# A change to a kernel

A Trainium2 kernel in Tile for eight cores. Each change is traced through the code before it is run; then its result is given, and at the end why.

## The inputs

From the reference program:

~~~python
kernel_name = 'mk_cond_resid_d4_seqx_r4_1e3813'
~~~

The reference program's inputs, by name, type and shape, before any split over the cores:

~~~text
x: bfloat16 [16, 256, 256]
cond_1024: bfloat16 [16, 256]
L0_cond_Wx: bfloat16 [256, 256]
L0_cond_Wh: bfloat16 [256, 256]
L0_cond_b: bfloat16 [256]
L1_cond_Wx: bfloat16 [256, 1024]
L1_cond_Wh: bfloat16 [256, 1024]
L1_cond_b: bfloat16 [1024]
L2_cond_gate_w: bfloat16 [768, 4]
L2_cond_gate_b: bfloat16 [4]
L2_cond_time_w: bfloat16 [256, 8]
L2_cond_time_b: bfloat16 [8]
L2_cond_ew1: bfloat16 [4, 256, 1024]
L2_cond_eb1: bfloat16 [4, 1024]
L2_cond_ew2: bfloat16 [4, 1024, 256]
L2_cond_eb2: bfloat16 [4, 256]
L2_cond_sw1: bfloat16 [256, 1024]
L2_cond_sb1: bfloat16 [1024]
L2_cond_sw2: bfloat16 [1024, 256]
L2_cond_sb2: bfloat16 [256]
L3_cond_base_up: bfloat16 [256, 256]
L3_cond_base_down: bfloat16 [256, 256]
L3_cond_ln_gamma: bfloat16 [256]
L3_cond_ln_beta: bfloat16 [256]
L3_cond_W1: bfloat16 [256, 256]
L3_cond_bias1: bfloat16 [256]
L3_cond_W2: bfloat16 [256, 8192]
L3_cond_bias2: bfloat16 [8192]
~~~

## The kernel

This version passes the check below.

~~~python
import ml_dtypes
import numpy as np
from concourse import bass, mybir
from concourse.libnrt import PhysicalAddress, logical_to_physical_core_id
from concourse.replica_groups import get_dma_mask_from_physical
F32 = mybir.dt.float32
BF = mybir.dt.bfloat16
I32 = mybir.dt.int32
U32 = mybir.dt.uint32
ACT = mybir.ActivationFunctionType
ALU = mybir.AluOpType
AX = mybir.AxisListType
ET = mybir.EngineType
L = 8
C = 32
T = 256
TOL = 2.0 ** -6
def input_shard_spec():
    sh = ("core_a", "core_b", "hbm")
    return {"x": (sh, None, None), "cond_1024": (sh, None)}
def kernel(tc, ins, outs):
    nc = tc.nc
    out = outs[0]
    V, S, G, PE, SY = nc.vector, nc.scalar, nc.gpsimd, nc.tensor, nc.sync
    t_i = np.arange(T)
    head = (t_i < 85).astype(np.float32)
    wrist = ((t_i >= 85) & (t_i < 170)).astype(np.float32)
    prop = (t_i >= 170).astype(np.float32)
    aggm = np.stack([np.ones(T) / 256.0, (head + prop) / 171.0, (wrist + prop) / 171.0])
    cf = np.zeros((12, 1056), np.float32)
    cf[:, 0:256] = np.repeat(aggm, 4, axis=0)
    cf[:, 256:260] = np.tile(np.eye(4), (3, 1))
    cf[0:2, 260:516] = wrist[None]
    cf[0:2, 516:772] = head[None]
    cf[0, 772:900] = 1.0
    cf[1, 900:1028] = 1.0
    cf[0:8, 1028] = (0.5, 0.5, 1.0, 1.0, 0.5, 0.5, 0.5, 0.5)
    cf[0:2, 1029] = -0.5
    cf[0:2, 1030:1032] = np.eye(2)
    cbf = np.zeros((128, 1152), np.float32)
    cbf[:, 0:128] = np.eye(128)
    cbf[0:8, 128:640] = np.repeat(np.eye(8), 64, axis=1)
    cbf[:, 640:896] = wrist[None]
    cbf[:, 896:1152] = head[None]
    const_f = nc.inline_tensor(cf, name="const_f")
    const_b = nc.inline_tensor(cbf.astype(ml_dtypes.bfloat16), name="const_b")
    with (
        tc.sbuf_pool(name="w", bufs=1) as w,
        tc.sbuf_pool(name="wk", bufs=3) as wk,
        tc.sbuf_pool(name="hmp", bufs=6) as hmp,
        tc.psum_pool(name="ps", bufs=1) as psp,
    ):
        P = [psp.tile([128, 512], F32, name=f"P{i}") for i in range(8)]
        cb = w.tile([128, 1152], BF, name="cb")
        S.dma_start(out=cb[:, 0:128], in_=const_b[:, 0:128])
        xr = w.tile([128, 4, 256], BF, name="xr")
        xv = ins["x"].rearrange("b (h p) d -> p (b h) d", p=128)
        SY.dma_start(out=xr[:], in_=xv)
        rowa = w.tile([6, 128], BF, name="rowa")
        r1 = lambda nm: ins[nm].rearrange("(c p) -> c p", p=128)
        r2 = lambda nm: ins[nm].rearrange("e (c p) -> (e c) p", p=128)
        S.dma_start(out=rowa[0:2], in_=r1("L0_cond_b"))
        S.dma_start(out=rowa[2:6], in_=r2("cond_1024"))
        def wload(eng, nm, kc, n):
            t = w.tile([128, kc, n], BF, name=nm)
            eng.dma_start(out=t[:], in_=ins[nm].rearrange("(c p) n -> p c n", p=128))
            return t
        wx0 = wload(SY, "L0_cond_Wx", 2, 256)
        wh0 = wload(SY, "L0_cond_Wh", 2, 256)
        cst = w.tile([12, 1056], F32, name="cst")
        G.dma_start(out=cst[:], in_=const_f[:, :])
        condr = w.tile([2, 256], BF, name="condr")
        G.dma_start(out=condr[:], in_=ins["cond_1024"][:, :])
        rows = w.tile([56, 128], BF, name="rows")
        R_EB1, R_SB1, R_BI, R_GA, R_BE, R_EB2, R_SB2 = 0, 32, 40, 42, 44, 46, 54
        G.dma_start(out=rows[R_BI:R_BI + 2], in_=r1("L3_cond_bias1"))
        G.dma_start(out=rows[R_GA:R_GA + 2], in_=r1("L3_cond_ln_gamma"))
        G.dma_start(out=rows[R_BE:R_BE + 2], in_=r1("L3_cond_ln_beta"))
        G.dma_start(out=rows[R_EB1:R_EB1 + 32], in_=r2("L2_cond_eb1"))
        G.dma_start(out=rows[R_SB1:R_SB1 + 8], in_=r1("L2_cond_sb1"))
        G.dma_start(out=rows[R_EB2:R_EB2 + 8], in_=r2("L2_cond_eb2"))
        G.dma_start(out=rows[R_SB2:R_SB2 + 2], in_=r1("L2_cond_sb2"))
        w1 = wload(SY, "L3_cond_W1", 2, 256)
        S.dma_start(out=cb[:, 128:1152], in_=const_b[:, 128:1152])
        brow = w.tile([8, 128], BF, name="brow")
        b1v = r1("L1_cond_b")
        for d_, s_ in ((0, 0), (2, 6), (4, 2), (6, 4)):
            S.dma_start(out=brow[d_:d_ + 2], in_=b1v[s_:s_ + 2])
        wx1 = wload(SY, "L1_cond_Wx", 2, 1024)
        wh1 = wload(SY, "L1_cond_Wh", 2, 1024)
        gb = w.tile([2, 4], BF, name="gb")
        tb = w.tile([2, 8], BF, name="tb")
        for i in range(2):
            G.dma_start(out=gb[i:i + 1], in_=ins["L2_cond_gate_b"].rearrange("(o n) -> o n", o=1))
            G.dma_start(out=tb[i:i + 1], in_=ins["L2_cond_time_b"].rearrange("(o n) -> o n", o=1))
        bup = wload(SY, "L3_cond_base_up", 2, 256)
        bdn = wload(SY, "L3_cond_base_down", 2, 256)
        tw = wload(SY, "L2_cond_time_w", 2, 8)
        gw = w.tile([128, 2, 3, 4], BF, name="gw")
        for a in range(3):
            SY.dma_start(out=gw[:, :, a, :], in_=ins["L2_cond_gate_w"][a * 256:(a + 1) * 256, :].rearrange("(c p) e -> p c e", p=128))
        bi2 = w.tile([128, 8, 8], BF, name="bi2")
        SY.dma_start(out=bi2[:], in_=ins["L3_cond_bias2"].rearrange("(s p r) -> p s r", p=128, r=8))
        w2 = w.tile([128, 2, 8192], BF, name="w2")
        w2v = ins["L3_cond_W2"].rearrange("(c p) n -> p c n", p=128)
        for q in range(4):
            SY.dma_start(out=w2[:, :, q * 2048:(q + 1) * 2048], in_=w2v[:, :, q * 2048:(q + 1) * 2048])
        sw1 = wload(SY, "L2_cond_sw1", 2, 1024)
        sw2 = wload(SY, "L2_cond_sw2", 8, 256)
        ew1 = w.tile([128, 4 * 2048], BF, name="ew1")
        ew2 = w.tile([128, 4 * 2048], BF, name="ew2")
        for e in range(4):
            SY.dma_start(out=ew1[:, e * 2048:(e + 1) * 2048].rearrange("p (c n) -> p c n", c=2),
                         in_=ins["L2_cond_ew1"][e].rearrange("(c p) n -> p c n", p=128))
            SY.dma_start(out=ew2[:, e * 2048:(e + 1) * 2048].rearrange("p (c n) -> p c n", c=8),
                         in_=ins["L2_cond_ew2"][e].rearrange("(c p) n -> p c n", p=128))
        idb = cb[:, 0:128]
        ind8 = cb[0:8, 128:640]
        aggt = cst[:, 0:256]
        sel4 = cst[:, 256:260]
        selr = cst[0:2, 772:1028]
        every = w.tile([128, 7, 2, 512], BF, name="every")
        xT = w.tile([128, L, 2, 2, C], BF, name="xT")
        xw0 = w.tile([128, L, 2, 2, C], BF, name="xw0")
        H0 = w.tile([128, L + 1, 2, 2, C], BF, name="H0")
        x1T = w.tile([128, L, 2, 2, C], BF, name="x1T")
        xw1 = w.tile([128, L, 2, 8, C], BF, name="xw1")
        H1 = w.tile([128, L + 1, 2, 2, C], BF, name="H1")
        Dst = w.tile([128, 2, 2, C], F32, name="Dst")
        Dw = w.tile([128, 2, 2, C], F32, name="Dw")
        Dend = w.tile([128, 2, 2, C], F32, name="Dend")
        x2T = w.tile([128, 2, 2, T], BF, name="x2T")
        id2 = w.tile([128, 128], BF, name="id2")
        cola = w.tile([128, 6], F32, name="cola")
        cols = w.tile([128, 56], F32, name="cols")
        lb = w.tile([128, 8], F32, name="lb")
        cond_c = cola[:, 2:6].rearrange("p (b c) -> p c b", c=2)
        ORD = (0, 1, 6, 7, 2, 3, 4, 5)
        zt = w.tile([128, 512], BF, name="zt")
        dmy = w.tile([128, 1], F32, name="dmy")
        mu = w.tile([2, 1], F32, name="mu")
        cen = w.tile([2, 256], F32, name="cen")
        sq = w.tile([2, 256], F32, name="sq")
        var = w.tile([2, 1], F32, name="var")
        cT = w.tile([128, 2, 2], BF, name="cT")
        hT = w.tile([128, 2, 2], BF, name="hT")
        wpad = w.tile([128, 8, 2, 32], BF, name="wpad")
        wT = w.tile([64, 4, 256], BF, name="wT")
        wdn = w.tile([128, 2, 2, 256], BF, name="wdn")
        wup = w.tile([128, 2, 2, 256], BF, name="wup")
        sil = w.tile([128, 4], F32, name="sil")
        twf = w.tile([128, 2, 8], F32, name="twf")
        mod = w.tile([2, 8], F32, name="mod")
        def rnn_step(l, final, bank, keep=False):
            ps = P[bank][:, 0:128].rearrange("p (h n) -> p h n", h=2)
            PE.matmul(ps, lhsT=idb, rhs=xw0[:, l].rearrange("p h b k -> p (h b k)"), start=True, stop=False)
            for kc in range(2):
                for hc in range(2):
                    PE.matmul(ps[:, hc, :], lhsT=wh0[:, kc, hc * 128:(hc + 1) * 128],
                              rhs=H0[:, l, kc].rearrange("p b k -> p (b k)"), start=False, stop=hc + kc == 2)
            if l == L - 1 and not final:
                S.activation(H0[:, 0].rearrange("p h b k -> p (h b) k")[:, :, 1:C],
                             P[bank][:, 0:128].rearrange("p (h k) -> p h k", h=4)[:, :, 0:C - 1], ACT.Tanh)
            if l < L - 1 or final or keep:
                S.activation(H0[:, l + 1].rearrange("p h b k -> p (h b k)"), P[bank][:, 0:128], ACT.Tanh)
        def rnn_pre(l, b, bank):
            PE.matmul(P[bank][:, 0:64].rearrange("p (h k) -> p h k", h=2), lhsT=idb, rhs=xw0[:, l, :, b, :],
                      start=True, stop=False)
        def rnn_half(l, b, bank):
            ps = P[bank][:, 0:64].rearrange("p (h k) -> p h k", h=2)
            for kc in range(2):
                for hc in range(2):
                    PE.matmul(ps[:, hc, :], lhsT=wh0[:, kc, hc * 128:(hc + 1) * 128], rhs=H0[:, l, kc, b, :],
                              start=False, stop=hc + kc == 2)
            if l == L - 1:
                S.activation(H0[:, 0, :, b, 1:C], ps[:, :, 0:C - 1], ACT.Tanh)
            S.activation(H0[:, l + 1, :, b, :], ps, ACT.Tanh)
        def x1_add(l):
            G.tensor_tensor(x1T[:, l].rearrange("p h b k -> p (h b k)"), xT[:, l].rearrange("p h b k -> p (h b k)"),
                            H0[:, l + 1].rearrange("p h b k -> p (h b k)"), op=ALU.add)
        def lstm_in(l, g, bank=7):
            act = g == 1
            half = P[bank][:, g * 256:(g + 1) * 256]
            pj = half.rearrange("p (m n) -> p m n", m=4)
            if act:
                PE.matmul(half, lhsT=brow[:], rhs=ind8[:, 256:512], start=True, stop=False)
            for i in range(4):
                m = ORD[4 * g + i]
                for kc in range(2):
                    PE.matmul(pj[:, i, :], lhsT=wx1[:, kc, m * 128:(m + 1) * 128],
                              rhs=x1T[:, l, kc].rearrange("p b k -> p (b k)"),
                              start=not act and i + kc == 0, stop=i == 3 and kc == 1)
            src = half.rearrange("p (m b k) -> p m b k", m=4, b=2)
            dst = xw1[:, l, :, 4 * g:4 * g + 4, :].rearrange("p b m k -> p m b k")
            if act:
                for b in range(2):
                    S.activation(dst[:, :, b, :], src[:, :, b, :], ACT.Copy)
            else:
                for b in range(2):
                    V.tensor_tensor(dst[:, :, b, :], src[:, :, b, :],
                                    lb[:, 0:4].unsqueeze(2).to_broadcast([128, 4, C]), op=ALU.add)
        PARTS = ((2, 4, 6), (0, 0, 4), (4, 6, 8))
        def lstm_pre(l, b):
            for bk, m0, m1 in PARTS:
                PE.matmul(P[bk + b][:, 0:(m1 - m0) * C], lhsT=idb, rhs=xw1[:, l, b, m0:m1].rearrange("p m k -> p (m k)"),
                          start=True, stop=False)
        def lstm_step(l, b, src, final, prefix, middle, first=False):
            sg = wk.tile([128, 8, C], F32, name=f"sg{b}")
            t1 = wk.tile([128, 2, C], F32, name=f"t1{b}")
            t2 = wk.tile([128, 2, C], F32, name=f"t2{b}")
            th = wk.tile([128, 2, C], F32, name=f"th{b}")
            n = C - 1 if (l == L - 1 and not final) else C
            if l < L - 1:
                dst, hd = Dw[:, b], H1[:, l + 1, b]
            elif final:
                dst, hd = Dend[:, b], H1[:, L, b]
            else:
                dst, hd = Dst[:, b, :, 1:C], H1[:, 0, b, :, 1:C]
            def gate_act(bk, m0, m1):
                S.activation(sg[:, m0:m1].rearrange("p m k -> p (m k)"), P[bk + b][:, 0:(m1 - m0) * C], ACT.Tanh)
            if first:
                S.activation(sg[:], xw1[:, l, b], ACT.Tanh)
                V.scalar_tensor_tensor(dst, sg[:, 0:2, 0:n], 1.0, sg[:, 2:4, 0:n], op0=ALU.add, op1=ALU.mult)
            else:
                prefix()
                for bk, m0, m1 in PARTS:
                    for i in range(m0, m1):
                        m = ORD[i]
                        for kc in range(2):
                            PE.matmul(P[bk + b][:, (i - m0) * C:(i - m0 + 1) * C], lhsT=wh1[:, kc, m * 128:(m + 1) * 128],
                                      rhs=H1[:, l, b, kc, :], start=False, stop=i == m1 - 1 and kc == 1)
                gate_act(*PARTS[0])
                if middle:
                    middle[0]()
                V.scalar_tensor_tensor(t2[:, :, 0:n], sg[:, 4:6, 0:n], 1.0, src[:, b, :, 0:n], op0=ALU.add, op1=ALU.mult)
                gate_act(*PARTS[1])
                if middle:
                    middle[1]()
                gate_act(*PARTS[2])
                V.scalar_tensor_tensor(t1[:, :, 0:n], sg[:, 0:2, 0:n], 1.0, sg[:, 2:4, 0:n], op0=ALU.add, op1=ALU.mult)
                V.scalar_tensor_tensor(dst, t2[:, :, 0:n], 0.5, t1[:, :, 0:n], op0=ALU.mult, op1=ALU.add)
            def tail_a():
                S.activation(th[:, :, 0:n], dst, ACT.Tanh, scale=0.5)
            def tail_b():
                V.scalar_tensor_tensor(hd, sg[:, 6:8, 0:n], 1.0, th[:, :, 0:n], op0=ALU.add, op1=ALU.mult)
                if final:
                    V.scalar_tensor_tensor(x2T[:, :, b, :].rearrange("p c (k l) -> p l c k", l=L)[:, l], hd, 0.5,
                                           x1T[:, l, :, b, :], op0=ALU.mult, op1=ALU.add)
            return tail_a, tail_b
        def f_hidden(ic):
            ph = P[7][:, 68 + 2 * ic:70 + 2 * ic]
            for kc in range(2):
                PE.matmul(ph, lhsT=w1[:, kc, ic * 128:(ic + 1) * 128], rhs=cT[:, kc, :], start=kc == 0, stop=kc == 1)
            S.activation(hT[:, ic, :], ph, ACT.Gelu, bias=cols[:, R_BI + ic:R_BI + ic + 1])
        wp = P[6][:, 0:128].rearrange("p (s r b) -> p s r b", s=8, r=8)
        def f_w2(sc, r):
            for kc in range(2):
                PE.matmul(wp[:, sc, r, :], lhsT=w2[:, kc, sc * 1024 + r:(sc + 1) * 1024:8], rhs=hT[:, kc, :],
                          start=kc == 0, stop=kc == 1)
        def f_wpad(b):
            V.tensor_tensor(wpad[:, :, b, 0:8], wp[:, :, :, b], bi2[:], op=ALU.add)
        def f_wt(sg_):
            h_ = (sg_ % 2) * 256
            for dc in range(2):
                PE.matmul(P[7][0:64, h_ + dc * 128:h_ + (dc + 1) * 128], lhsT=wpad[:, 2 * sg_ + dc].rearrange("p b r -> p (b r)"),
                          rhs=idb, start=dc == 0, stop=dc == 1)
            V.tensor_copy(wT[:, sg_], P[7][0:64, h_:h_ + 256])
        def f_wdn(b, ch):
            rs, sl, pd = slice(b * 32, b * 32 + 8), slice(ch * 128, (ch + 1) * 128), P[6][:, 0:256]
            PE.matmul(pd, lhsT=wT[rs, 2, sl], rhs=wT[rs, 3, :], start=True, stop=False)
            PE.matmul(pd, lhsT=idb, rhs=bdn[:, ch, :], start=False, stop=True)
            V.tensor_copy(wdn[:, b, ch, :], pd)
        def f_wup(b, ch):
            rs, sl, pu = slice(b * 32, b * 32 + 8), slice(ch * 128, (ch + 1) * 128), P[7][:, 256:512]
            PE.matmul(pu, lhsT=wT[rs, 1, sl], rhs=wT[rs, 0, :], start=True, stop=False)
            for kc in range(2):
                PE.matmul(pu[:, kc * 128:(kc + 1) * 128], lhsT=bup[:, kc, sl], rhs=idb, start=False, stop=kc == 1)
            V.tensor_copy(wup[:, b, ch, :], pu)
        silv = sil[:].rearrange("p (b c) -> p c b", c=2)
        def f_mod():
            S.activation(sil[:], cola[:, 2:6], ACT.Tanh, scale=0.5)
            V.tensor_scalar(sil[:], sil[:], 1.0, 0.5, op0=ALU.add, op1=ALU.mult)
            V.tensor_tensor(sil[:], sil[:], cola[:, 2:6], op=ALU.mult)
            V.tensor_copy(twf[:], tw[:])
            for kc in range(2):
                PE.matmul(P[7][0:2, 0:8], lhsT=silv[:, kc, :], rhs=twf[:, kc, :], start=kc == 0, stop=kc == 1)
            V.tensor_tensor(mod[:], P[7][0:2, 0:8], tb[:], op=ALU.add)
            V.tensor_scalar(mod[:, 0:4], mod[:, 0:4], 1.0, None, op0=ALU.add)
        with tc.manual_schedule(engines={ET.PE, ET.Activation, ET.DVE, ET.Pool}):
            V.memset(zt[:], 0.0)
            V.memset(dmy[:], 0.0)
            V.memset(Dst[:], 0.0)
            V.memset(H0[:, 0, :, :, 1:C], 0.0)
            V.memset(wpad[:], 0.0)
            S.activation(dmy[:], dmy[:], ACT.Gelu)
            for i in range(6):
                PE.matmul(P[6][:], lhsT=zt[:, 0:128], rhs=zt[:], start=True, stop=True)
            for kc in range(2):
                for b in range(2):
                    pt = P[2 * kc + b]
                    for h in range(2):
                        PE.matmul(pt[:, h * 128:(h + 1) * 128], lhsT=xr[:, 2 * b + h, kc * 128:(kc + 1) * 128], rhs=idb,
                                  start=h == 0, stop=h == 1)
                    pv = pt[:, 0:256].rearrange("p (k l) -> p l k", l=L)
                    if b == 0:
                        V.tensor_copy(xT[:, :, kc, b, :], pv)
                    else:
                        S.activation(xT[:, :, kc, b, :], pv, ACT.Copy)
            PE.matmul(P[7][:, 0:6], lhsT=rowa[:], rhs=idb[0:6, 0:6], start=True, stop=True)
            V.tensor_copy(cola[:], P[7][:, 0:6])
            for q in range(2):
                lq = slice(4 * q, 4 * q + 4)
                pj = P[4 + q][:].rearrange("p (h l n) -> p h l n", h=2, l=4)
                for kc in range(2):
                    for hc in range(2):
                        PE.matmul(pj[:, hc], lhsT=wx0[:, kc, hc * 128:(hc + 1) * 128],
                                  rhs=xT[:, lq, kc, :, :].rearrange("p l b k -> p l (b k)"),
                                  start=kc + hc == 0, stop=kc + hc == 2)
                xq = xw0[:, lq].rearrange("p l h b k -> p h l (b k)")
                V.tensor_scalar(xq[:, 0], pj[:, 0], cola[:, 0:1], None, op0=ALU.add)
                S.activation(xq[:, 1], pj[:, 1], ACT.Identity, bias=cola[:, 1:2])
            V.tensor_copy(H0[:, 0, :, :, 0], cond_c)
            V.tensor_scalar(id2[:], idb, 2.0, None, op0=ALU.mult)
            S.activation(H0[:, 1].rearrange("p h b k -> p (h b k)"), xw0[:, 0].rearrange("p h b k -> p (h b k)"), ACT.Tanh)
            def p_mean():
                V.reduce_sum(mu[:], condr[:], axis=AX.X)
                V.tensor_scalar(mu[:], mu[:], 1.0 / 256, None, op0=ALU.mult)
                V.tensor_scalar(cen[:], condr[:], mu[:], None, op0=ALU.subtract)
                V.scalar_tensor_tensor(sq[:], cen[:], 1.0, cen[:], op0=ALU.mult, op1=ALU.mult, accum_out=var[:])
                V.tensor_scalar(var[:], var[:], 1.0 / 256, 1e-5, op0=ALU.mult, op1=ALU.add)
                G.tensor_tensor(var[:], var[:], cst[0:2, 1029:1030], op=ALU.pow)
            def p_lstm_w():
                for kc in range(2):
                    V.tensor_scalar(wx1[:, kc, 0:768], wx1[:, kc, 0:768], 0.5, None, op0=ALU.mult)
                V.tensor_scalar(brow[:], brow[:], cst[0:8, 1028:1029], None, op0=ALU.mult)
                PE.matmul(P[7][:, 72:80], lhsT=brow[:], rhs=idb[0:8, 0:8], start=True, stop=True)
                V.tensor_copy(lb[:], P[7][:, 72:80])
                V.tensor_scalar(H1[:, 0, :, :, 0], cond_c.rearrange("p c b -> p b c"), 2.0, None, op0=ALU.mult)
            def p_lstm_wh():
                for kc in range(2):
                    V.tensor_scalar(wh1[:, kc, 0:768], wh1[:, kc, 0:768], 0.25, None, op0=ALU.mult)
                    V.tensor_scalar(wh1[:, kc, 768:1024], wh1[:, kc, 768:1024], 0.5, None, op0=ALU.mult)
            def p_cols():
                PE.matmul(P[7][:, 8:64], lhsT=rows[:], rhs=idb[0:56, 0:56], start=True, stop=True)
                V.tensor_copy(cols[:], P[7][:, 8:64])
                V.tensor_scalar(cen[:], cen[:], var[:], None, op0=ALU.mult)
                for kc in range(2):
                    pc = P[7][:, 64 + 2 * kc:66 + 2 * kc]
                    PE.matmul(pc, lhsT=cen[:, kc * 128:(kc + 1) * 128], rhs=cst[0:2, 1030:1032], start=True, stop=True)
                    V.tensor_scalar(cT[:, kc, :], pc, cols[:, R_GA + kc:R_GA + kc + 1], cols[:, R_BE + kc:R_BE + kc + 1],
                                    op0=ALU.mult, op1=ALU.add)
            bank = lambda l, b: 2 * b + l % 2
            for b in range(2):
                rnn_pre(1, b, bank(1, b))
            p_mean()
            for l in range(1, L):
                for b in range(2):
                    rnn_half(l, b, bank(l, b))
                if l < L - 1:
                    for b in range(2):
                        rnn_pre(l + 1, b, bank(l + 1, b))
                if l >= 3:
                    x1_add(l)
                if l == 2:
                    p_lstm_w()
                if l == 3:
                    p_lstm_wh()
                if l >= 4:
                    lstm_in(l - 1, 0)
                    lstm_in(l - 1, 1)
            G.memset(every[:], 0.0)
            fillers = []
            def fill(n):
                for _ in range(min(n, len(fillers))):
                    fillers.pop(0)()
            f = lambda fn, *a: fillers.append(lambda: fn(*a))
            seq = [(0, l) for l in range(3, L)] + [(p, l) for p in range(1, 4) for l in range(L)]
            tail = None
            for n_, (p, l) in enumerate(seq):
                final = p == 3
                if n_ == 0:
                    f(rnn_step, 0, False, 6)
                    f(rnn_step, 1, False, 6)
                    f(lstm_in, 7, 0)
                    f(lstm_in, 7, 1)
                    for k in range(2, L):
                        f(rnn_step, k, False, 6)
                    for k in range(L):
                        f(lambda k=k: (rnn_step(k, True, 6), x1_add(k)))
                        if k > 0:
                            f(lstm_in, k - 1, 0)
                            f(lstm_in, k - 1, 1)
                    f(lstm_in, 7, 0)
                    f(lstm_in, 7, 1)
                    f(p_cols)
                    f(f_hidden, 0)
                    f(f_hidden, 1)
                    f(f_mod)
                    for sc in range(8):
                        for r in range(8):
                            f(f_w2, sc, r)
                    f(f_wpad, 0)
                    f(f_wpad, 1)
                    for k in range(4):
                        f(f_wt, k)
                    for b in range(2):
                        for ch in range(2):
                            f(f_wdn, b, ch)
                            f(f_wup, b, ch)
                nxt = seq[n_ + 1] if n_ + 1 < len(seq) else None
                for b in range(2):
                    new_tail = lstm_step(l, b, Dst if l == 0 else Dw, final, lambda: None, tail, first=n_ == 0)
                    if n_ == 0 and tail:
                        tail[0]()
                        tail[1]()
                    tail = new_tail
                    k = 2 if p < 2 else 3
                    fill(1)
                    o = seq[n_] if b == 0 else nxt
                    if o and not (b == 0 and n_ == 0):
                        lstm_pre(o[1], 1 - b)
                    fill(k - 1)
            tail[0]()
            tail[1]()
            fill(len(fillers))
        lg = w.tile([2, 8], F32, name="lg")
        V.memset(lg[:], -1e30)
        sml = {nm: w.tile([2, n], dt_, name=nm) for nm, n, dt_ in (
            ("tp", 8, F32), ("ti", 8, U32), ("tic", 2, I32), ("tif", 2, F32), ("ex", 4, F32), ("en", 4, F32),
            ("zz", 2, F32))}
        wsm = w.tile([2, 6], F32, name="wsm")
        wb = w.tile([128, 2, 6], F32, name="wb")
        gs = w.tile([12, 2], F32, name="gs")
        gj = w.tile([12, 512], F32, name="gj")
        wm = w.tile([128, 2, 2, T], F32, name="wm")
        eb = w.tile([128, 2, 2, 10], F32, name="eb")
        acc = [w.tile([128, 2, T], F32, name=f"acc{b}") for b in range(2)]
        x3T = w.tile([128, 2, 2, T], BF, name="x3T")
        def gate():
            for kc in range(2):
                PE.matmul(P[7][0:12, :], lhsT=gw[:, kc].rearrange("p a e -> p (a e)"),
                          rhs=x2T[:, kc].rearrange("p b t -> p (b t)"), start=kc == 0, stop=kc == 1)
            for b in range(2):
                V.scalar_tensor_tensor(gj[:, b * T:(b + 1) * T], P[7][0:12, b * T:(b + 1) * T], 1.0, aggt,
                                       op0=ALU.mult, op1=ALU.mult, accum_out=gs[:, b:b + 1])
            PE.matmul(P[7][0:2, 0:4], lhsT=gs[:], rhs=sel4, start=True, stop=True)
            V.tensor_tensor(lg[:, 0:4], P[7][0:2, 0:4], gb[:], op=ALU.add)
            V.tensor_tensor(lg[:, 0:4], lg[:, 0:4], mod[:, 0:4], op=ALU.mult)
            V.tensor_tensor(lg[:, 0:4], lg[:, 0:4], mod[:, 4:8], op=ALU.add)
            tp, ti, tic, tif = (sml[k] for k in ("tp", "ti", "tic", "tif"))
            ex, en, zz = (sml[k] for k in ("ex", "en", "zz"))
            wj = wsm[:, 0:2]
            V.max(tp[:], lg[:])
            V.max_index(ti[:], tp[:], lg[:])
            V.tensor_copy(tif[:], ti[:, 0:2])
            V.tensor_scalar(tif[:], tif[:], 3.0, None, op0=ALU.min)
            V.tensor_copy(tic[:], tif[:])
            V.tensor_scalar(ex[:], tp[:, 0:4], tp[:, 0:1], None, op0=ALU.subtract)
            S.activation(ex[:], ex[:], ACT.Tanh, scale=0.5)
            V.tensor_scalar(en[:], ex[:], -1.0, 1.0, op0=ALU.mult, op1=ALU.add)
            V.reciprocal(en[:], en[:])
            V.scalar_tensor_tensor(ex[:], ex[:], 1.0, en[:], op0=ALU.add, op1=ALU.mult, accum_out=zz[:, 0:1])
            V.tensor_tensor(zz[:, 1:2], ex[:, 0:1], ex[:, 1:2], op=ALU.add)
            V.scalar_tensor_tensor(zz[:, 1:2], zz[:, 0:1], 1e-8, zz[:, 1:2], op0=ALU.mult, op1=ALU.add)
            V.reciprocal(zz[:, 1:2], zz[:, 1:2])
            V.tensor_scalar(wj, ex[:, 0:2], zz[:, 1:2], None, op0=ALU.mult)
            for q, ei in ((2, 1.0), (4, 2.0)):
                V.scalar_tensor_tensor(wsm[:, q:q + 2], tif[:], ei, wj, op0=ALU.is_equal, op1=ALU.mult)
        def choose():
            why = "max_index of 4 finite logits among 8, clamped to 3 before the load"
            pev = {}
            for b in range(2):
                for j in range(2):
                    v = nc.values_load(sml["tic"][b:b + 1, j:j + 1], engines=[ET.PE, ET.DVE], min_val=0, max_val=3,
                                       skip_runtime_bounds_check_because=why)
                    pev[b, j] = v
                    V.tensor_copy(eb[:, b, j, 0:8], cols[:, bass.ds(v * 8 + R_EB1, 8)])
                    V.tensor_copy(eb[:, b, j, 8:10], cols[:, bass.ds(v * 2 + R_EB2, 2)])
                PE.matmul(P[7][:, 0:6], lhsT=selr[:, b * 128:(b + 1) * 128], rhs=wsm[:], start=True, stop=True)
                V.tensor_copy(wb[:, b], P[7][:, 0:6])
                V.tensor_scalar(wb[:, b, 2:6], wb[:, b, 2:6], -1.0, None, op0=ALU.mult)
                for j in range(2):
                    V.tensor_scalar(wm[:, b, j], cb[:, 640:896], wb[:, b, 2 + j:3 + j], wb[:, b, j:j + 1], op0=ALU.mult, op1=ALU.add)
                    V.scalar_tensor_tensor(wm[:, b, j], cb[:, 896:1152], wb[:, b, 4 + j:5 + j], wm[:, b, j], op0=ALU.mult, op1=ALU.add)
            return pev
        cnt = [0, 0]
        def ffn(b, w1f, w2f, bias):
            py = P[4 + cnt[1] % 3]
            cnt[1] += 1
            for hc in range(8):
                ph_ = P[cnt[0] % 4]
                cnt[0] += 1
                for kc in range(2):
                    PE.matmul(ph_[:, 0:T], lhsT=w1f(kc, hc), rhs=x2T[:, kc, b, :], start=kc == 0, stop=kc == 1)
                hm = hmp.tile([128, T], BF, name="hm")
                S.activation(hm[:], ph_[:, 0:T], ACT.Gelu_apprx_tanh, bias=bias(hc))
                for dc in range(2):
                    PE.matmul(py[:, dc * T:(dc + 1) * T], lhsT=w2f(hc, dc), rhs=hm[:], start=hc == 0 and dc == 0,
                              stop=hc == 7 and dc == 1)
            return py
        def ffn_shared(b):
            py = ffn(b, lambda kc, hc: sw1[:, kc, hc * 128:(hc + 1) * 128],
                     lambda hc, dc: sw2[:, hc, dc * 128:(dc + 1) * 128],
                     lambda hc: cols[:, R_SB1 + hc:R_SB1 + hc + 1])
            for dc in range(2):
                V.scalar_tensor_tensor(acc[b][:, dc], py[:, dc * T:(dc + 1) * T], cols[:, R_SB2 + dc:R_SB2 + dc + 1],
                                       x2T[:, dc, b, :], op0=ALU.add, op1=ALU.add)
        def ffn_expert(b, j, v):
            py = ffn(b, lambda kc, hc: ew1[:, bass.ds(v * 2048 + (kc * 1024 + hc * 128), 128)],
                     lambda hc, dc: ew2[:, bass.ds(v * 2048 + (hc * 256 + dc * 128), 128)],
                     lambda hc: eb[:, b, j, hc:hc + 1])
            tj = wk.tile([128, 2, T], F32, name="tj")
            for dc in range(2):
                V.scalar_tensor_tensor(tj[:, dc], py[:, dc * T:(dc + 1) * T], eb[:, b, j, 8 + dc:9 + dc],
                                       wm[:, b, j, :], op0=ALU.add, op1=ALU.mult)
            dst = acc[b][:] if j == 0 else x3T[:, :, b, :]
            V.tensor_tensor(dst, acc[b][:], tj[:], op=ALU.add)
        def moe():
            gate()
            ffn_shared(0)
            pev = choose()
            ffn_shared(1)
            for b in range(2):
                for j in range(2):
                    ffn_expert(b, j, pev[b, j])
        outsb = w.tile([128, 2, 2, 256], BF, name="outsb")
        midT = w.tile([128, 2, 2, T], BF, name="midT")
        def l3(b):
            pmd = P[b][:].rearrange("p (c t) -> p c t", c=2)
            for lc in range(2):
                for dc in range(2):
                    PE.matmul(pmd[:, lc], lhsT=wdn[:, b, dc, lc * 128:(lc + 1) * 128], rhs=x3T[:, dc, b, :],
                              start=dc == 0, stop=dc == 1)
            S.activation(midT[:, b].rearrange("p c t -> p (c t)"), P[b][:], ACT.Gelu)
            po = P[2 + b][:].rearrange("p (t d) -> p t d", t=2)
            for tt in range(2):
                ts_ = slice(tt * 128, (tt + 1) * 128)
                for lc in range(2):
                    PE.matmul(po[:, tt], lhsT=midT[:, b, lc, ts_], rhs=wup[:, b, lc, :], start=lc == 0, stop=False)
                for dc in range(2):
                    PE.matmul(po[:, tt, dc * 128:(dc + 1) * 128], lhsT=x3T[:, dc, b, ts_], rhs=id2[:], start=False, stop=dc == 1)
            V.tensor_copy(outsb[:, b], po)
        moe()
        for b in range(2):
            l3(b)
        ok = w.tile([128, 4], F32, name="ok")
        d0 = wk.tile([128, 4, C - 1], F32, name="d0")
        def conv(j, a, b_, tol):
            V.tensor_tensor(d0[:], a, b_, op=ALU.subtract)
            V.tensor_reduce(ok[:, j:j + 1], d0[:], axis=AX.XY, op=ALU.max, apply_absolute_value=True)
            V.tensor_scalar(ok[:, j:j + 1], ok[:, j:j + 1], tol, None, op0=ALU.is_le)
        fl = lambda t: t.rearrange("p a b k -> p (a b) k")
        conv(0, fl(H0[:, 0])[:, :, 1:C], fl(H0[:, L])[:, :, 0:C - 1], TOL)
        conv(1, fl(H1[:, 0])[:, :, 1:C], fl(H1[:, L])[:, :, 0:C - 1], 2 * TOL)
        conv(2, fl(Dst[:])[:, :, 1:C], fl(Dend[:])[:, :, 0:C - 1], 2 * TOL)
        V.memset(ok[:, 3:4], 1.0)
        PE.matmul(P[7][0:1, 0:3], lhsT=ok[:, 3:4], rhs=ok[:, 0:3], start=True, stop=True)
        okc = w.tile([1, 1], F32, name="okc")
        flag = w.tile([1, 1], I32, name="flag")
        V.reduce_sum(okc[:], P[7][0:1, 0:3], axis=AX.X)
        V.tensor_copy(flag[:], okc[:])
        rv = nc.values_load(flag[:], min_val=0, max_val=384,
                            skip_runtime_bounds_check_because="a count of at most 3 x 128 true comparisons")
        with tc.If(rv < 384, preferred_fallthrough_block=False):
            def serial(l, b, final):
                lstm_pre(l, b)
                ta, tb_ = lstm_step(l, b, Dst if l == 0 else Dw, final, lambda: None, None)
                ta()
                tb_()
            with tc.For_i(0, C - 1, 1):
                for l in range(L):
                    rnn_step(l, False, 6)
            for l in range(L):
                rnn_step(l, True, 6)
                x1_add(l)
                lstm_in(l, 0)
                lstm_in(l, 1)
            with tc.For_i(0, C - 1, 1):
                for l in range(L):
                    for b in range(2):
                        serial(l, b, False)
            for l in range(L):
                for b in range(2):
                    serial(l, b, True)
            moe()
            for b in range(2):
                l3(b)
        outv = out[:, :, :].rearrange("(r b) (t p) d -> p r (b t) d", b=2, p=128)
        for b in range(2):
            SY.dma_start(out=outv[:, 0, 2 * b:2 * b + 2], in_=outsb[:, b])
        with tc.collective(replica_groups=[list(range(8))], shared_outs=[every[:]], sems=2) as cc:
            for arm in tc.SwitchCoreId([ET.Pool]):
                rank = arm.logical % 8
                phys = [logical_to_physical_core_id(arm.logical - rank + r, arm.node_id_4, trn_type="TRN2") for r in range(8)]
                masks = [get_dma_mask_from_physical(phys[r], phys[0]) for r in range(8)]
                root = PhysicalAddress.from_phys(phys[0])
                if not rank:
                    cc.wait_entry_barrier(synchronizes=[every[:]])
                for b in range(2):
                    if rank:
                        cc.remote_dma(every[:, rank - 1, b], outsb[:, b].rearrange("p t d -> p (t d)"), remote_sem=cc.sems[b],
                                      pid=root.pnc, routing_id=root.rid, dma_engine_mask=masks[rank])
                    else:
                        cc.wait_inc(cc.sems[b], sum(bin(m).count("1") for m in masks[1:]), acquire=[every[:, :, b]])
        for b in range(2):
            for r in range(1, 8):
                SY.dma_start(out=outv[:, r, 2 * b:2 * b + 2], in_=every[:, r - 1, b].rearrange("p (t d) -> p t d", t=2))
~~~

## The check

Each version is built for the chip and then run in the instruction-level simulator with its race detector on. The run must end, and the outputs must be finite and agree with the reference within bounds. A version can fail by a data race, a semaphore race, a deadlock, NaN or inf, wrong values, a read of memory that it has not written, or a refusal by the build. The simulator fills memory that was never written with NaN and refuses most reads of bytes that still belong to an earlier tile. Tile gives a tile its slot at its first write; tiles of one tag take their slots in the order in which the code first writes them, while other ready work may be reordered; a deadlock over slots is found when the kernel is built.

## Change 1, to the kernel above

~~~diff
--- before.py
+++ after.py
@@ -67,10 +67,17 @@
             return t
         wx0 = wload(SY, "L0_cond_Wx", 2, 256)
         wh0 = wload(SY, "L0_cond_Wh", 2, 256)
+        brow = w.tile([8, 128], BF, name="brow")
+        b1v = r1("L1_cond_b")
+        for d_, s_ in ((0, 0), (2, 6), (4, 4), (6, 2)):
+            SY.dma_start(out=brow[d_:d_ + 2], in_=b1v[s_:s_ + 2])
+        wx1 = wload(SY, "L1_cond_Wx", 2, 1024)
+        SY.dma_start(out=cb[:, 128:1152], in_=const_b[:, 128:1152])
+        wh1 = wload(SY, "L1_cond_Wh", 2, 1024)
+        condr = w.tile([2, 256], BF, name="condr")
+        G.dma_start(out=condr[:], in_=ins["cond_1024"][:, :])
         cst = w.tile([12, 1056], F32, name="cst")
         G.dma_start(out=cst[:], in_=const_f[:, :])
-        condr = w.tile([2, 256], BF, name="condr")
-        G.dma_start(out=condr[:], in_=ins["cond_1024"][:, :])
         rows = w.tile([56, 128], BF, name="rows")
         R_EB1, R_SB1, R_BI, R_GA, R_BE, R_EB2, R_SB2 = 0, 32, 40, 42, 44, 46, 54
         G.dma_start(out=rows[R_BI:R_BI + 2], in_=r1("L3_cond_bias1"))
@@ -81,13 +88,6 @@
         G.dma_start(out=rows[R_EB2:R_EB2 + 8], in_=r2("L2_cond_eb2"))
         G.dma_start(out=rows[R_SB2:R_SB2 + 2], in_=r1("L2_cond_sb2"))
         w1 = wload(SY, "L3_cond_W1", 2, 256)
-        S.dma_start(out=cb[:, 128:1152], in_=const_b[:, 128:1152])
-        brow = w.tile([8, 128], BF, name="brow")
-        b1v = r1("L1_cond_b")
-        for d_, s_ in ((0, 0), (2, 6), (4, 2), (6, 4)):
-            S.dma_start(out=brow[d_:d_ + 2], in_=b1v[s_:s_ + 2])
-        wx1 = wload(SY, "L1_cond_Wx", 2, 1024)
-        wh1 = wload(SY, "L1_cond_Wh", 2, 1024)
         gb = w.tile([2, 4], BF, name="gb")
         tb = w.tile([2, 8], BF, name="tb")
         for i in range(2):
@@ -135,7 +135,7 @@
         cols = w.tile([128, 56], F32, name="cols")
         lb = w.tile([128, 8], F32, name="lb")
         cond_c = cola[:, 2:6].rearrange("p (b c) -> p c b", c=2)
-        ORD = (0, 1, 6, 7, 2, 3, 4, 5)
+        ORD = (0, 1, 6, 7, 4, 5, 2, 3)
         zt = w.tile([128, 512], BF, name="zt")
         dmy = w.tile([128, 1], F32, name="dmy")
         mu = w.tile([2, 1], F32, name="mu")
@@ -178,33 +178,26 @@
         def x1_add(l):
             G.tensor_tensor(x1T[:, l].rearrange("p h b k -> p (h b k)"), xT[:, l].rearrange("p h b k -> p (h b k)"),
                             H0[:, l + 1].rearrange("p h b k -> p (h b k)"), op=ALU.add)
-        def lstm_in(l, g, bank=7):
-            act = g == 1
-            half = P[bank][:, g * 256:(g + 1) * 256]
-            pj = half.rearrange("p (m n) -> p m n", m=4)
-            if act:
-                PE.matmul(half, lhsT=brow[:], rhs=ind8[:, 256:512], start=True, stop=False)
-            for i in range(4):
-                m = ORD[4 * g + i]
+        def lstm_in(l, g, bank):
+            pj = P[bank][:].rearrange("p (m n) -> p m n", m=8)
+            for i in range(4 * g, 4 * g + 4):
                 for kc in range(2):
-                    PE.matmul(pj[:, i, :], lhsT=wx1[:, kc, m * 128:(m + 1) * 128],
-                              rhs=x1T[:, l, kc].rearrange("p b k -> p (b k)"),
-                              start=not act and i + kc == 0, stop=i == 3 and kc == 1)
-            src = half.rearrange("p (m b k) -> p m b k", m=4, b=2)
-            dst = xw1[:, l, :, 4 * g:4 * g + 4, :].rearrange("p b m k -> p m b k")
-            if act:
-                for b in range(2):
-                    S.activation(dst[:, :, b, :], src[:, :, b, :], ACT.Copy)
-            else:
-                for b in range(2):
-                    V.tensor_tensor(dst[:, :, b, :], src[:, :, b, :],
-                                    lb[:, 0:4].unsqueeze(2).to_broadcast([128, 4, C]), op=ALU.add)
-        PARTS = ((2, 4, 6), (0, 0, 4), (4, 6, 8))
-        def lstm_pre(l, b):
-            for bk, m0, m1 in PARTS:
+                    PE.matmul(pj[:, i, :], lhsT=wx1[:, kc, ORD[i] * 128:(ORD[i] + 1) * 128],
+                              rhs=x1T[:, l, kc].rearrange("p b k -> p (b k)"), start=i + kc == 0, stop=False)
+            if g == 1:
+                PE.matmul(P[bank][:, 256:512], lhsT=brow[:], rhs=ind8[:, 256:512], start=False, stop=True)
+                src = P[bank][:].rearrange("p (m b k) -> p m b k", m=8, b=2)
+                dst = xw1[:, l].rearrange("p b m k -> p m b k")
+                V.tensor_tensor(dst[:, 0:4], src[:, 0:4],
+                                lb[:, 0:4].unsqueeze(2).unsqueeze(3).to_broadcast([128, 4, 2, C]), op=ALU.add)
+                S.activation(dst[:, 4:8], src[:, 4:8], ACT.Copy)
+        EARLY = ((0, 6, 8), (2, 0, 6))
+        LATE = ((0, 6, 8), (2, 0, 4), (4, 4, 6))
+        def lstm_pre(l, b, parts):
+            for bk, m0, m1 in parts:
                 PE.matmul(P[bk + b][:, 0:(m1 - m0) * C], lhsT=idb, rhs=xw1[:, l, b, m0:m1].rearrange("p m k -> p (m k)"),
                           start=True, stop=False)
-        def lstm_step(l, b, src, final, prefix, middle, first=False):
+        def lstm_step(l, b, src, final, parts, middle, first=False):
             sg = wk.tile([128, 8, C], F32, name=f"sg{b}")
             t1 = wk.tile([128, 2, C], F32, name=f"t1{b}")
             t2 = wk.tile([128, 2, C], F32, name=f"t2{b}")
@@ -222,33 +215,34 @@
                 S.activation(sg[:], xw1[:, l, b], ACT.Tanh)
                 V.scalar_tensor_tensor(dst, sg[:, 0:2, 0:n], 1.0, sg[:, 2:4, 0:n], op0=ALU.add, op1=ALU.mult)
             else:
-                prefix()
-                for bk, m0, m1 in PARTS:
+                for bk, m0, m1 in parts:
                     for i in range(m0, m1):
                         m = ORD[i]
                         for kc in range(2):
                             PE.matmul(P[bk + b][:, (i - m0) * C:(i - m0 + 1) * C], lhsT=wh1[:, kc, m * 128:(m + 1) * 128],
                                       rhs=H1[:, l, b, kc, :], start=False, stop=i == m1 - 1 and kc == 1)
-                gate_act(*PARTS[0])
+                gate_act(*parts[0])
                 if middle:
                     middle[0]()
-                V.scalar_tensor_tensor(t2[:, :, 0:n], sg[:, 4:6, 0:n], 1.0, src[:, b, :, 0:n], op0=ALU.add, op1=ALU.mult)
-                gate_act(*PARTS[1])
+                V.scalar_tensor_tensor(t2[:, :, 0:n], sg[:, 6:8, 0:n], 1.0, src[:, b, :, 0:n], op0=ALU.add, op1=ALU.mult)
+                gate_act(*parts[1])
                 if middle:
                     middle[1]()
-                gate_act(*PARTS[2])
+                for part in parts[2:]:
+                    gate_act(*part)
                 V.scalar_tensor_tensor(t1[:, :, 0:n], sg[:, 0:2, 0:n], 1.0, sg[:, 2:4, 0:n], op0=ALU.add, op1=ALU.mult)
                 V.scalar_tensor_tensor(dst, t2[:, :, 0:n], 0.5, t1[:, :, 0:n], op0=ALU.mult, op1=ALU.add)
             def tail_a():
                 S.activation(th[:, :, 0:n], dst, ACT.Tanh, scale=0.5)
             def tail_b():
-                V.scalar_tensor_tensor(hd, sg[:, 6:8, 0:n], 1.0, th[:, :, 0:n], op0=ALU.add, op1=ALU.mult)
+                V.scalar_tensor_tensor(hd, sg[:, 4:6, 0:n], 1.0, th[:, :, 0:n], op0=ALU.add, op1=ALU.mult)
                 if final:
-                    V.scalar_tensor_tensor(x2T[:, :, b, :].rearrange("p c (k l) -> p l c k", l=L)[:, l], hd, 0.5,
-                                           x1T[:, l, :, b, :], op0=ALU.mult, op1=ALU.add)
+                    (V if l == L - 1 else G).scalar_tensor_tensor(
+                        x2T[:, :, b, :].rearrange("p c (k l) -> p l c k", l=L)[:, l], hd, 0.5,
+                        x1T[:, l, :, b, :], op0=ALU.mult, op1=ALU.add)
             return tail_a, tail_b
         def f_hidden(ic):
-            ph = P[7][:, 68 + 2 * ic:70 + 2 * ic]
+            ph = P[6 + ic][:, 68:70]
             for kc in range(2):
                 PE.matmul(ph, lhsT=w1[:, kc, ic * 128:(ic + 1) * 128], rhs=cT[:, kc, :], start=kc == 0, stop=kc == 1)
             S.activation(hT[:, ic, :], ph, ACT.Gelu, bias=cols[:, R_BI + ic:R_BI + ic + 1])
@@ -259,12 +253,11 @@
                           start=kc == 0, stop=kc == 1)
         def f_wpad(b):
             V.tensor_tensor(wpad[:, :, b, 0:8], wp[:, :, :, b], bi2[:], op=ALU.add)
-        def f_wt(sg_):
-            h_ = (sg_ % 2) * 256
+        def f_wt(sg_, bank):
             for dc in range(2):
-                PE.matmul(P[7][0:64, h_ + dc * 128:h_ + (dc + 1) * 128], lhsT=wpad[:, 2 * sg_ + dc].rearrange("p b r -> p (b r)"),
+                PE.matmul(P[bank][0:64, dc * 128:(dc + 1) * 128], lhsT=wpad[:, 2 * sg_ + dc].rearrange("p b r -> p (b r)"),
                           rhs=idb, start=dc == 0, stop=dc == 1)
-            V.tensor_copy(wT[:, sg_], P[7][0:64, h_:h_ + 256])
+            V.tensor_copy(wT[:, sg_], P[bank][0:64, 0:256])
         def f_wdn(b, ch):
             rs, sl, pd = slice(b * 32, b * 32 + 8), slice(ch * 128, (ch + 1) * 128), P[6][:, 0:256]
             PE.matmul(pd, lhsT=wT[rs, 2, sl], rhs=wT[rs, 3, :], start=True, stop=False)
@@ -330,12 +323,13 @@
                 V.tensor_scalar(var[:], var[:], 1.0 / 256, 1e-5, op0=ALU.mult, op1=ALU.add)
                 G.tensor_tensor(var[:], var[:], cst[0:2, 1029:1030], op=ALU.pow)
             def p_lstm_w():
+                V.tensor_scalar(H1[:, 0, :, :, 0], cond_c.rearrange("p c b -> p b c"), 2.0, None, op0=ALU.mult)
+                V.tensor_scalar(brow[:], brow[:], cst[0:8, 1028:1029], None, op0=ALU.mult)
                 for kc in range(2):
                     V.tensor_scalar(wx1[:, kc, 0:768], wx1[:, kc, 0:768], 0.5, None, op0=ALU.mult)
-                V.tensor_scalar(brow[:], brow[:], cst[0:8, 1028:1029], None, op0=ALU.mult)
+            def p_lb():
                 PE.matmul(P[7][:, 72:80], lhsT=brow[:], rhs=idb[0:8, 0:8], start=True, stop=True)
                 V.tensor_copy(lb[:], P[7][:, 72:80])
-                V.tensor_scalar(H1[:, 0, :, :, 0], cond_c.rearrange("p c b -> p b c"), 2.0, None, op0=ALU.mult)
             def p_lstm_wh():
                 for kc in range(2):
                     V.tensor_scalar(wh1[:, kc, 0:768], wh1[:, kc, 0:768], 0.25, None, op0=ALU.mult)
@@ -344,85 +338,93 @@
                 PE.matmul(P[7][:, 8:64], lhsT=rows[:], rhs=idb[0:56, 0:56], start=True, stop=True)
                 V.tensor_copy(cols[:], P[7][:, 8:64])
                 V.tensor_scalar(cen[:], cen[:], var[:], None, op0=ALU.mult)
-                for kc in range(2):
-                    pc = P[7][:, 64 + 2 * kc:66 + 2 * kc]
-                    PE.matmul(pc, lhsT=cen[:, kc * 128:(kc + 1) * 128], rhs=cst[0:2, 1030:1032], start=True, stop=True)
-                    V.tensor_scalar(cT[:, kc, :], pc, cols[:, R_GA + kc:R_GA + kc + 1], cols[:, R_BE + kc:R_BE + kc + 1],
-                                    op0=ALU.mult, op1=ALU.add)
+            def p_cond(kc):
+                pc = P[6 + kc][:, 64:66]
+                PE.matmul(pc, lhsT=cen[:, kc * 128:(kc + 1) * 128], rhs=cst[0:2, 1030:1032], start=True, stop=True)
+                V.tensor_scalar(cT[:, kc, :], pc, cols[:, R_GA + kc:R_GA + kc + 1], cols[:, R_BE + kc:R_BE + kc + 1],
+                                op0=ALU.mult, op1=ALU.add)
             bank = lambda l, b: 2 * b + l % 2
+            ibank = lambda l: 5 + l % 3
             for b in range(2):
                 rnn_pre(1, b, bank(1, b))
-            p_mean()
+            p_lstm_w()
             for l in range(1, L):
                 for b in range(2):
                     rnn_half(l, b, bank(l, b))
+                    if b == 0 and l >= 5:
+                        lstm_in(l - 2, 0, ibank(l - 2))
                 if l < L - 1:
                     for b in range(2):
                         rnn_pre(l + 1, b, bank(l + 1, b))
                 if l >= 3:
                     x1_add(l)
-                if l == 2:
-                    p_lstm_w()
                 if l == 3:
+                    p_lb()
+                if l == 4:
                     p_lstm_wh()
-                if l >= 4:
-                    lstm_in(l - 1, 0)
-                    lstm_in(l - 1, 1)
-            G.memset(every[:], 0.0)
-            fillers = []
-            def fill(n):
-                for _ in range(min(n, len(fillers))):
-                    fillers.pop(0)()
-            f = lambda fn, *a: fillers.append(lambda: fn(*a))
+                if l >= 5:
+                    lstm_in(l - 2, 1, ibank(l - 2))
             seq = [(0, l) for l in range(3, L)] + [(p, l) for p in range(1, 4) for l in range(L)]
+            at = [[] for _ in range(2 * len(seq) + 8)]
+            def f(hs, fn, *a):
+                at[hs].append(lambda: fn(*a))
+            for r in range(4):
+                f(r // 2, rnn_step, r, False, 4)
+            for r in range(4, L):
+                f(r - 2, rnn_step, r, False, 4)
+            for r in range(L):
+                f(6 + 2 * r, lambda r=r: (rnn_step(r, True, 4), x1_add(r)))
+                f(7 + 2 * r, lstm_in, r, 0, ibank(r))
+                f(8 + 2 * r, lstm_in, r, 1, ibank(r))
+            for l_, h_ in ((6, 1), (7, 3)):
+                f(h_, lstm_in, l_, 0, ibank(l_))
+                f(h_ + 1, lstm_in, l_, 1, ibank(l_))
+            f(0, p_mean)
+            f(4, lambda: G.memset(every[:], 0.0))
+            f(22, f_mod)
+            f(23, p_cols)
+            f(24, p_cond, 0)
+            f(24, p_cond, 1)
+            f(25, f_hidden, 0)
+            f(25, f_hidden, 1)
+            hs = 27
+            for q in range(64):
+                f(hs + q // 3, f_w2, q // 8, q % 8)
+            hs += 22
+            f(hs, f_wpad, 0)
+            f(hs, f_wpad, 1)
+            hs += 1
+            for k in range(4):
+                f(hs, f_wt, k, 6 + k % 2)
+                hs += 1
+            for b in range(2):
+                for ch in range(2):
+                    f(hs, f_wdn, b, ch)
+                    f(hs + 1, f_wup, b, ch)
+                    hs += 2
             tail = None
             for n_, (p, l) in enumerate(seq):
-                final = p == 3
-                if n_ == 0:
-                    f(rnn_step, 0, False, 6)
-                    f(rnn_step, 1, False, 6)
-                    f(lstm_in, 7, 0)
-                    f(lstm_in, 7, 1)
-                    for k in range(2, L):
-                        f(rnn_step, k, False, 6)
-                    for k in range(L):
-                        f(lambda k=k: (rnn_step(k, True, 6), x1_add(k)))
-                        if k > 0:
-                            f(lstm_in, k - 1, 0)
-                            f(lstm_in, k - 1, 1)
-                    f(lstm_in, 7, 0)
-                    f(lstm_in, 7, 1)
-                    f(p_cols)
-                    f(f_hidden, 0)
-                    f(f_hidden, 1)
-                    f(f_mod)
-                    for sc in range(8):
-                        for r in range(8):
-                            f(f_w2, sc, r)
-                    f(f_wpad, 0)
-                    f(f_wpad, 1)
-                    for k in range(4):
-                        f(f_wt, k)
-                    for b in range(2):
-                        for ch in range(2):
-                            f(f_wdn, b, ch)
-                            f(f_wup, b, ch)
-                nxt = seq[n_ + 1] if n_ + 1 < len(seq) else None
+                parts = EARLY if n_ < 15 else LATE
                 for b in range(2):
-                    new_tail = lstm_step(l, b, Dst if l == 0 else Dw, final, lambda: None, tail, first=n_ == 0)
+                    new_tail = lstm_step(l, b, Dst if l == 0 else Dw, p == 3, parts, tail, first=n_ == 0)
                     if n_ == 0 and tail:
                         tail[0]()
                         tail[1]()
                     tail = new_tail
-                    k = 2 if p < 2 else 3
-                    fill(1)
-                    o = seq[n_] if b == 0 else nxt
-                    if o and not (b == 0 and n_ == 0):
-                        lstm_pre(o[1], 1 - b)
-                    fill(k - 1)
+                    todo = at[2 * n_ + b]
+                    if todo:
+                        todo.pop(0)()
+                    m = n_ + b
+                    if 0 < m < len(seq):
+                        lstm_pre(seq[m][1], 1 - b, EARLY if m < 15 else LATE)
+                    for fn in todo:
+                        fn()
             tail[0]()
             tail[1]()
-            fill(len(fillers))
+            S.activation(dmy[:], zt[:, 0:1], ACT.Gelu_apprx_tanh)
+            for hs in range(2 * len(seq), len(at)):
+                for fn in at[hs]:
+                    fn()
         lg = w.tile([2, 8], F32, name="lg")
         V.memset(lg[:], -1e30)
         sml = {nm: w.tile([2, n], dt_, name=nm) for nm, n, dt_ in (
@@ -563,8 +565,8 @@
                             skip_runtime_bounds_check_because="a count of at most 3 x 128 true comparisons")
         with tc.If(rv < 384, preferred_fallthrough_block=False):
             def serial(l, b, final):
-                lstm_pre(l, b)
-                ta, tb_ = lstm_step(l, b, Dst if l == 0 else Dw, final, lambda: None, None)
+                lstm_pre(l, b, LATE)
+                ta, tb_ = lstm_step(l, b, Dst if l == 0 else Dw, final, LATE, None)
                 ta()
                 tb_()
             with tc.For_i(0, C - 1, 1):
@@ -573,8 +575,8 @@
             for l in range(L):
                 rnn_step(l, True, 6)
                 x1_add(l)
-                lstm_in(l, 0)
-                lstm_in(l, 1)
+                lstm_in(l, 0, 7)
+                lstm_in(l, 1, 7)
             with tc.For_i(0, C - 1, 1):
                 for l in range(L):
                     for b in range(2):
~~~

### Trace

1. Hunks in order.
   - Loads: `brow`, `wx1`, the tail of `cb`, and `wh1` move up, now all on the SY queue. `condr` goes before `cst`. The `brow` row pairs change to (4,4),(6,2).
   - `ORD` becomes (0,1,6,7,4,5,2,3).
   - `lstm_in`: takes a bank, uses the full 512 columns, and has one `start` per bank. The bias matmul comes last, with one V add and one S copy.
   - `PARTS` becomes `EARLY`/`LATE`, passed as `parts`. `lstm_step` swaps `sg` 4:6 and 6:8.
   - The residual in `tail_b` goes to G unless l is 7.
   - `f_hidden`, `f_wt` and `p_cond` use P[6] and P[7].
   - `p_lstm_w` is split, and its matmul part becomes `p_lb`.
   - The FIFO of fillers becomes the table `at` of half-steps. A Gelu_apprx_tanh on `dmy` is added.
   - Fallback calls are updated.

2. Loads. `b1v = r1("L1_cond_b")` now stands earlier; is `r1` defined by then? Its lambda stands before `wx0`, as do `cb`, `const_b` and `nc`. `brow`, `wx1`, `wh1` and `condr` keep their names and shapes, and each is still written whole: the four 2-row pieces fill rows 0 to 7. Tile makes the semaphores, so moving queues removes no hand-written wait. Closed.

3. Gate order. Do the slots, biases and scales still agree? Slot pairs now hold chunks 0-1, 6-7, 4-5, 2-3. `brow` destination rows 0, 2, 4, 6 take source rows 0, 6, 4, 2, which is the same permutation.
   - The old code used slot 4:6 (chunks 2,3) against `src` in `t2`, and slot 6:8 (chunks 4,5) in `tail_b`. The new `t2` reads `sg[:, 6:8]`, which is chunks 2,3; the new `tail_b` reads `sg[:, 4:6]`, which is chunks 4,5.
   - Column 1028 is (0.5,0.5,1,1,0.5,0.5,0.5,0.5), so the swapped rows share a scale. The scaling of `wx1` and `wh1` goes by original chunks and is untouched by `ORD`. All agree.

4. `lstm_in` accumulation. The only `start` is at i=0, kc=0. PSUM rules in the Trainium skill say it clears the written-bits of the whole 2 KiB bank on the quadrants written, and a later matmul without it overwrites where the bit is clear.
   - So i=1..3, and i=4..7 in the g=1 call, overwrite at kc=0 and add at kc=1. The bias matmul then adds over columns 256:512, using `ind8[:, 256:512]`, which selects rows 4..7. The result is right provided nothing touches the bank or x1T between g=0 and g=1.

5. Does anything come between? `ibank(l)` is 5 + l%3.
   - Main loop: l=5 gives lstm_in(3) in bank 5, l=6 gives l 4 in bank 6, l=7 gives l 5 in bank 7. Between the halves only banks 0..3 are used by `rnn_half` and `rnn_pre`, and `x1_add(l)` writes a different slice. `p_lb` uses P[7] at l=3.
   - Table: lstm_in(6) bank 5 at half-steps 1,2; lstm_in(7) bank 6 at 3,4; final r at 7+2r and 8+2r. For r=0 bank 5 at 7,8; r=4 bank 6 at 15,16; r=7 bank 6 at 21,22. `rnn_step` is on bank 4. At 22, `lstm_in(7,1)` was appended before `f_mod`, which is on bank 7 anyway. No intruder is found.

6. Operand legality. `dst[:, 0:4]` is [128,4,2,32] with steps 32, 256, 1, three free dimensions. The DVE page of the skill gives `tensor_tensor` three 3-D patterns; a partition start plus element step pairs leaves exactly three free dimensions. `src` is contiguous, and `lb` broadcasts with steps 1, 0, 0. Only one input is from PSUM. The S copy has the same three dimensions. V and S read different halves of one bank, but they touch one PSUM tile, and Tile orders two engines in the same bank. This closes on count.

7. Parts. Does each `lstm_step` read what its `lstm_pre` opened?
   - At (n_, b=0), m = n_, opening b=1 of that step. At b=1, m = n_+1, opening b=0 of the next. The choice `m < 15` matches `n_ < 15`. Trip 0: m=0 is skipped and `first` uses `xw1` directly. Trip n_=14, b=1: m=15 gives LATE for b=0, banks 0, 2, 4. Last trip: m=29 is refused.
   - EARLY (2,0,6) needs 192 columns, within 512. EARLY has no third part, and `parts[2:]` is empty, yet `sg` 0:8 is covered by 6:8 and 0:6. LATE covers 6:8, 0:4, 4:6.
   - Banks 4 and 5 begin for LSTM at half-steps 29 and 30. Their last other uses are `rnn_step(7,True,4)` at 20 and `lstm_in(6,1)` in bank 5 at 20. Disjoint.

8. Are `xw1` values in place before each pre? Pass 0: l=6 is complete at 2, pre for n=3 at 5; l=7 is complete at 4, pre at 7. Pass 1: pre for l is at 2(5+l)-1 = 9+2l, while the final `xw1[l]` ends at 8+2l. l=0: 8 against 9; l=7: 22 against 23. All good. RNN: steps 0..7 at 0,0,1,1,2,3,4,5, then the final sweep from 6, in order. The convergence check and fallback remain.

9. Setup order. `p_lstm_w` runs before l=1: `brow`, `cst`, `wx1` and `cola` are loaded or written earlier. `p_lb` at l=3 gives `lb` before the first `lstm_in` at l=5. `p_lstm_wh` at l=4 precedes the first use of `wh1`. `p_mean` at 0 precedes `p_cols` at 23.

10. Tail of the table. `f_mod` 22, `p_cols` 23, `p_cond` 24, `f_hidden` 25 (both cT halves ready), f_w2 27 to 27+21=48, `f_wpad` 49, `f_wt` 50..53, `f_wdn`/`f_wup` 54..61. `at` has 66 lists; the loop takes 0..57 and the last range 58..65, so nothing is lost. Arguments are bound per call, so reusing the name `hs` is harmless. f_wt(0) overwrites P[6] after `f_wpad` reads `wp`. In `f_w2`, each column pair opens and closes before the next `start`, so cleared bits do not lose a sum.

11. G `scalar_tensor_tensor`. Operands: `hd` (H1), x1T and x2T are all SBUF, so the no-PSUM rule is met. Each has two free dimensions. Can `hd` be replaced before G reads it? In pass 3, H1[:, l+1, b] has no later writer in the sequence, and Tile would order a fallback writer. `gate` reads x2T later under tracked dependencies. G writes only its own l column and V writes l=7. Whether Pool takes this opcode, the Trainium skill does not say outright; it describes Pool as running ordinary elementwise software kernels. Some doubt stays.

12. Slots and fallback. `wk` tags and their order of first write are unchanged, and the deferred tail still spans one half-step against three buffers. In the fallback, bank 7 for `lstm_in`, 6 for `rnn_step` and 0..5 for LATE do not clash. The added `dmy` activation reads `zt`, zeroed at the start.

13. Weighing. No ordering, bit or index fault was found. The riskiest new access is the split accumulation in `lstm_in`, closed by `start=i + kc == 0` with `ibank` keeping the bank private between the two calls. What remains is a possible refusal of the Pool operation at build. The forecast is a pass.

Verdict before the run: it passes the check (chance of passing: 77 in 100).

### Result

The version was refused by the build.

~~~text
ValueError: I-2092: Engine Pool is invalid for TensorScalarPtr instruction. Must be DVE. A scalar_tensor_tensor runs only on the Vector engine (DVE), and the compiler refuses the program. Use nc.vector.scalar_tensor_tensor
~~~

## Trying a fix

Step 11 left this open: the message's Pool is `G`, selected by `(V if l == L - 1 else G)` for pass 3 with l from 0 to 6. Only DVE accepts this opcode, so `V` must issue every residual. Other printed `G` compute calls are `tensor_tensor` or `memset`, and need no change.

~~~diff
--- before.py
+++ after.py
@@ -238,5 +238,5 @@
                 V.scalar_tensor_tensor(hd, sg[:, 4:6, 0:n], 1.0, th[:, :, 0:n], op0=ALU.add, op1=ALU.mult)
                 if final:
-                    (V if l == L - 1 else G).scalar_tensor_tensor(
+                    V.scalar_tensor_tensor(
                         x2T[:, :, b, :].rearrange("p c (k l) -> p l c k", l=L)[:, l], hd, 0.5,
                         x1T[:, l, :, b, :], op0=ALU.mult, op1=ALU.add)
~~~

The residual now runs on DVE for all eight l, with the operands of the starting kernel, so the named refusal is gone. No tile or semaphore is added. The remaining risk is a fault behind the refusal, such as the three free dimensions of the new `lstm_in` add or the half-step table. Recounting banks 4 to 7 and the `xw1` order finds none, so a pass is likely. Chance of passing: 88 in 100.

The patched version passed the check.

The run confirms that the build accepts the program and the check passes with this residual on `V`; the patched version was not run on a chip. The patch cures the fault and gives up the part of the change that put l from 0 to 6 on Pool. "`V` must issue every residual" is too strong: only the fused opcode is bound to DVE, and Pool takes `G.tensor_tensor`, as in `x1_add`. No other place needs mending.

## Why change 1 failed

The rule that decides the case comes from the build's message: a fused `scalar_tensor_tensor` belongs to the Vector engine, whatever memory its operands lie in. The first kernel kept to it, with this residual written as `V.scalar_tensor_tensor(x2T` and the arithmetic on Pool written as `G.tensor_tensor`. The selector also reached the fallback, through `serial(l, b, True)`, and the patched line covers both.

On a chip. The build refuses this version, so no program exists and nothing reaches a chip.

The trace in hindsight. Step 11 went wrong. It reached the deciding line, tested memory, dimension count and later writers of `hd`, then left the opcode at "Some doubt stays". Step 13 named a refusal of the Pool operation as the remaining risk, yet forecast a pass.

A general account of Pool as running elementwise kernels does not show that it takes a given fused operation. The first kernel gave a hint: its Pool arithmetic was all `G.tensor_tensor(...)`, while each `scalar_tensor_tensor` was on `V`. That was suggestive, not proof.

Step 6 overreaches too: "three 3-D patterns" is the Trainium skill's remark on the `s3s3d3_tt` layout, in the DVE page's passage on immediates, and does not by itself settle the operand's legality; the patched version does build with that add. The run of the patched version showed no second fault, and it keeps the rest of the code that the steps cleared.

To carry over. When a change moves an instruction from the Vector engine to Pool, check that Pool takes that very instruction, not only that its operands lie in SBUF; `scalar_tensor_tensor` is accepted on the Vector engine alone.
